# A change to a kernel

A Trainium2 kernel in raw Bass. Each change is traced through the code before it is run; then its result is given, and at the end why.

## The inputs

The reference program's inputs, by name, type and shape:

~~~text
r_dense_t: float32 [512, 256]
ids: int32 [512, 26]
tbl_0: float32 [1250, 64]
tbl_1: float32 [1000, 64]
tbl_2: float32 [12500, 64]
tbl_3: float32 [1000, 64]
tbl_4: float32 [1250, 64]
tbl_5: float32 [125000, 64]
tbl_6: float32 [1000, 64]
tbl_7: float32 [1000, 64]
tbl_8: float32 [1250, 64]
tbl_9: float32 [1250, 64]
tbl_10: float32 [125000, 64]
tbl_11: float32 [1250, 64]
tbl_12: float32 [1250, 64]
tbl_13: float32 [125000, 64]
tbl_14: float32 [12500, 64]
tbl_15: float32 [12500, 64]
tbl_16: float32 [1000, 64]
tbl_17: float32 [12500, 64]
tbl_18: float32 [1000, 64]
tbl_19: float32 [1000, 64]
tbl_20: float32 [12500, 64]
tbl_21: float32 [1000, 64]
tbl_22: float32 [12500, 64]
tbl_23: float32 [12500, 64]
tbl_24: float32 [1250, 64]
tbl_25: float32 [1250, 64]
W_top1: float32 [768, 512]
b_top1: float32 [512]
W_top2: float32 [512, 256]
b_top2: float32 [256]
W_top3: float32 [256, 1]
L0_rec_Wd: float32 [128, 256]
L0_rec_gd: float32 [128]
L0_rec_bd: float32 [128]
L0_rec_Ws: float32 [128, 64]
L0_rec_gs: float32 [128]
L0_rec_bs: float32 [128]
L0_rec_Wsi: float32 [32, 26]
L0_rec_gsi: float32 [32]
L0_rec_bsi: float32 [32]
L0_rec_Wl: float32 [512, 528]
L0_rec_gl: float32 [512]
L0_rec_bl: float32 [512]
~~~

## The kernel

This version passes the check below.

~~~python
from contextlib import ExitStack
import numpy as np
import concourse.bass as bass
from concourse import mybir
ALU = mybir.AluOpType
ACT = mybir.ActivationFunctionType
AX = mybir.AxisListType
F32 = mybir.dt.float32
BF16 = mybir.dt.bfloat16
I32 = mybir.dt.int32
P = 128
EPS = 1e-5
B = 512
NT = 26
D = 64
E = 128
PR = 32
NI = PR + 1
DD = 256
MD = 512
USED = 384
H1, H2 = 512, 256
TILES = B // P
CH = NT * P // P
PAIRS = CH // 2
PERIOD = CH // 2
SPC = 6
SPB = 512 // PR
BANKS = P // SPB
J, G = 4, P // 4
IW = PR + 2
NZ = IW - 1
QA, QB = 4, 9
SUM_SLOT = divmod(1, QB)
DENSE_SUM_SLOT = divmod(NZ, QB)
CONST_SLOT = divmod(NZ + 1, QB)
GZ = 8
ZSTEPS = G // GZ
PARTS = 3
LAG_TURN, LAG_EMBED, LAG_PROJECT, LAG_NORM_BANK, LAG_Z, LAG_COPY_Z = 0, 1, 3, 4, 5, 6
LAG_INTERACT, LAG_NORM_OUT, LAG_TURN_OUT = (7, 8, 9), 9, 10
LAG_LAYER_1, LAG_LAYER_2 = (11, 12), 13
DENSE_AT = (1, 3, 5)
FOLD_AT = 6
DK, HK, ZK = DD // P, H1 // P, USED // P
CONSTS = {"ws": 2 * E, "gs": E, "wsi_t": PR, "part_masks": 2 * PARTS, "bs": E, "eye": P, "gd": 1, "bd": 1,
          "gsi_p": 1, "gsi_q": QB, "bsi_col": P, "gl": ZK, "bl": ZK, "b1": HK, "b2": H2 // P, "w3": H2 // P}
VOCAB = [1250, 1000, 12500, 1000, 1250, 125000, 1000, 1000, 1250, 1250, 125000, 1250, 1250,
         125000, 12500, 12500, 1000, 12500, 1000, 1000, 12500, 1000, 12500, 12500, 1250, 1250]
def chunk_samples(c):
    return P * c // NT, (P * c + P - 1) // NT
def bank_pieces(k):
    half, kb = divmod(k, BANKS // 2)
    pieces = []
    for c in range(PERIOD):
        s0, s1 = chunk_samples(c)
        a, b = max(s0, SPB * kb), min(s1, SPB * kb + SPB - 1)
        if a <= b:
            pieces.append((half * PERIOD + c, a - s0, a - SPB * kb, b - a + 1))
    return pieces
def bank_after(u):
    return [k for k in range(BANKS) if bank_pieces(k)[-1][0] // 2 == u]
def z_after(u):
    return [k // 2 for k in bank_after(u) if k % 2]
def lagged(i, t, lag, own, before):
    if t >= lag:
        return [(i, t - lag)] if own else []
    return [(i - 1, t - lag + PAIRS)] if before else []
def behind(tile, n, depth):
    return not (isinstance(tile, int) and n < depth)
def build(nc, rows_at, tables, consts, wsi_blocks, dense, wl_slots, bsi_fold, w1, w2, y_out):
    with ExitStack() as ctx:
        def sb(name, shape, dt=F32):
            return ctx.enter_context(nc.sbuf_tensor(name, shape, dt))
        def psum(name, shape):
            return ctx.enter_context(nc.psum_tensor(name, shape, F32))
        def sem(name):
            return ctx.enter_context(nc.semaphore(name))
        consts_sb = sb("consts_sb", [P, sum(CONSTS.values())])
        def const(name, rows=P):
            names = list(CONSTS)
            at = sum(CONSTS[k] for k in names[:names.index(name)])
            return consts_sb[0:rows, at:at + CONSTS[name]]
        eye_sb = const("eye")
        ws_raw = const("ws").rearrange("p (r e) -> p r e", r=2)
        gs_sb, bs_sb = const("gs"), const("bs", PARTS * PARTS)
        wsit_raw, masks_sb = const("wsi_t", NT), const("part_masks", PARTS * PARTS)
        gd_sb, bd_sb, gl_sb, bl_sb = const("gd"), const("bd"), const("gl"), const("bl")
        gsi_p_sb, gsi_q_sb = const("gsi_p"), const("gsi_q")
        bsi_col_sb = const("bsi_col", PR)
        b1_sb, b2_sb, w3_sb = const("b1"), const("b2"), const("w3")
        rows_sb = sb("rows_sb", [P, 2, TILES * CH], I32)
        row_index = sb("row_index", [P, (TILES + 1) * CH], I32)
        tile_index = sb("tile_index", [P, CH], I32)
        ws_mean = sb("ws_mean", [P, 2])
        ws_c = sb("ws_c", [P, 2, E])
        wsi_raw = sb("wsi_raw", [P, PERIOD * SPC, PR])
        wsi_mean = sb("wsi_mean", [P, PERIOD * SPC])
        wsi_c = sb("wsi_c", [P, PERIOD * SPC, PR])
        wsit_mean = sb("wsit_mean", [NT, 1])
        wsit_c = sb("wsit_c", [NT, PR])
        ones_sb = sb("ones_sb", [NT, PARTS * PARTS])
        sc_sb = sb("sc_sb", [PARTS * PARTS, PR])
        bs_parts = sb("bs_parts", [PARTS * PARTS, E], BF16)
        sc_parts = sb("sc_parts", [PARTS * PARTS, PR], BF16)
        split_hi = sb("split_hi", [PARTS * PARTS, 2, PARTS, E], BF16)
        split_f = sb("split_f", [PARTS * PARTS, 2, 4, E])
        gsi_pq = sb("gsi_pq", [P, QB])
        bsi_fold_sb = sb("bsi_fold_sb", [P, QB, P])
        sum_raw = sb("sum_raw", [PR, MD])
        ones_e = sb("ones_e", [P, PR])
        dense_sum = sb("dense_sum", [P, TILES, J, G])
        wl_sb = sb("wl_sb", [P, QB, MD])
        w1_sb = sb("w1_sb", [P, ZK + DK, H1])
        w2_sb = sb("w2_sb", [P, HK, H2])
        eps_sb = sb("eps_sb", [P, 1])
        dense_wd = sb("dense_wd", [P, DK, B + E])
        dense_sb, wd_sb = dense_wd[:, :, 0:B], dense_wd[:, :, B:B + E]
        x_stats = sb("x_stats", [P, TILES, 6])
        x_mv = sb("x_mv", [P, TILES, 2])
        x_std = sb("x_std", [P, TILES])
        x_rstd = sb("x_rstd", [P, TILES])
        x_hat = sb("x_hat", [P, TILES, E])
        x_t = sb("x_t", [P, TILES, G, J])
        emb = sb("emb", [P, CH, D])
        emb_t = sb("emb_t", [P, PAIRS, P])
        sq_junk = sb("sq_junk", [P, 2, E])
        y_var = sb("y_var", [P, CH])
        y_std = sb("y_std", [P, CH])
        y_rstd = sb("y_rstd", [P, CH])
        y_norm = sb("y_norm", [P, CH, E])
        proj_sq = sb("proj_sq", [P, 2, SPB * PR])
        p_var = sb("p_var", [P, BANKS, SPB])
        p_std = sb("p_std", [P, BANKS, SPB])
        p_rstd = sb("p_rstd", [P, BANKS, SPB])
        items = sb("items", [P, P, IW])
        z_jp = sb("z_jp", [P, QA, G, QB])
        z_qp = sb("z_qp", [P, J, G, QB])
        o_stats = sb("o_stats", [P, 6])
        o_mv = sb("o_mv", [P, 2])
        o_std = sb("o_std", [P, 1])
        o_rstd = sb("o_rstd", [P, 1])
        o_hat = sb("o_hat", [P, USED])
        z_t = sb("z_t", [P, ZK, P])
        h1_t = sb("h1_t", [P, HK, P])
        h2_t = sb("h2_t", [P, H2 // P, P])
        y_sb = sb("y_sb", [1, TILES, G, J])
        ps_t = [psum(f"ps_t{r}", [P, P]) for r in range(2)]
        ps_y = [psum(f"ps_y{r}", [P, 2, E]) for r in range(2)]
        ps_p = [psum(f"ps_p{r}", [P, SPB * PR]) for r in range(2)]
        ps_z = psum("ps_z", [P, 512])
        ps_m = psum("ps_m", [P, 512])
        rows_loaded = sem("rows_loaded")
        consts_loaded = sem("consts_loaded")
        wsi_loaded = sem("wsi_loaded")
        x_loaded = sem("x_loaded")
        wl_loaded = sem("wl_loaded")
        top_loaded = sem("top_loaded")
        index_ready = sem("index_ready")
        dve_prep = sem("dve_prep")
        weights_ready = sem("weights_ready")
        sc_summed = sem("sc_summed")
        x_projected = sem("x_projected")
        x_std_ready = sem("x_std_ready")
        x_stats_ready = sem("x_stats_ready")
        x_hat_ready = sem("x_hat_ready")
        x_counted = sem("x_counted")
        x_rstd_ready = sem("x_rstd_ready")
        x_turned = sem("x_turned")
        x_ready = sem("x_ready")
        gathered = [sem(f"gathered{c}") for c in range(CH)]
        pair_turned = sem("pair_turned")
        pair_copied = sem("pair_copied")
        pair_embedded = sem("pair_embedded")
        y_squared = sem("y_squared")
        y_std_ready = sem("y_std_ready")
        y_rstd_ready = sem("y_rstd_ready")
        y_normed = sem("y_normed")
        bank_projected = sem("bank_projected")
        bank_squared = sem("bank_squared")
        p_var_ready = sem("p_var_ready")
        p_std_ready = sem("p_std_ready")
        p_rstd_ready = sem("p_rstd_ready")
        p_hat_ready = sem("p_hat_ready")
        dense_summed = sem("dense_summed")
        sums_folded = sem("sums_folded")
        const_folded = sem("const_folded")
        sum_raw_ready = sem("sum_raw_ready")
        wl_ready = sem("wl_ready")
        z_ready = sem("z_ready")
        z_copied = sem("z_copied")
        z_moved = sem("z_moved")
        wl_scaled = sem("wl_scaled")
        sums_taken = sem("sums_taken")
        x_summed = sem("x_summed")
        z_regrouped = sem("z_regrouped")
        m_free = sem("m_free")
        o_ready = sem("o_ready")
        o_stats_ready = sem("o_stats_ready")
        o_mv_ready = sem("o_mv_ready")
        o_std_ready = sem("o_std_ready")
        o_rstd_ready = sem("o_rstd_ready")
        o_hat_ready = sem("o_hat_ready")
        o_turned = sem("o_turned")
        z_t_ready = sem("z_t_ready")
        h1_summed = sem("h1_summed")
        h1_ready = sem("h1_ready")
        h2_summed = sem("h2_summed")
        h2_ready = sem("h2_ready")
        y_summed = sem("y_summed")
        y_stored = sem("y_stored")
        DS_ROWS = slice(PR * DENSE_SUM_SLOT[0], PR * DENSE_SUM_SLOT[0] + PR)
        HALVES = ((0, 7), (7, PAIRS))
        block = ctx.enter_context(nc.Block())
        @block.sync
        def _(sp):
            sp.dma_start(rows_sb[:], rows_at).then_inc(rows_loaded, 16)
            sp.dma_start(consts_sb[:], consts).then_inc(consts_loaded, 16)
            sp.dma_start(wsi_raw[:].rearrange("p a b -> p (a b)"), wsi_blocks).then_inc(wsi_loaded, 16)
            sp.dma_start(dense_wd[:], dense).then_inc(x_loaded, 16)
            sp.dma_start(wl_sb[:], wl_slots).then_inc(wl_loaded, 16)
            sp.dma_start(bsi_fold_sb[:], bsi_fold).then_inc(wl_loaded, 16)
            sp.dma_start(w1_sb[:], w1).then_inc(top_loaded, 16)
            sp.dma_start(w2_sb[:], w2).then_inc(top_loaded, 16)
            sp.wait_ge(m_free, TILES + 1)
            sp.dma_start(y_out, y_sb[:].rearrange("p a b c -> p (a b c)")).then_inc(y_stored, 16)
            sp.wait_ge(y_stored, 16)
        @block.gpsimd
        def _(pool):
            halves = pool.alloc_register("halves")
            pool.reg_mov(halves, 1)
            def gather():
                for c in range(CH):
                    for half, (lo, hi) in enumerate(HALVES):
                        if c == 2 * lo:
                            pool.wait_ge(index_ready, halves)
                            pool.reg_add(halves, halves, 1)
                    pool.indirect_dma_start(
                        out=emb[:, c, :], out_offset=None, in_=tables,
                        in_offset=bass.IndirectOffsetOnAxis(
                            ap=tile_index[:, c:c + 1], axis=0),
                    ).then_inc(gathered[c], 16)
            with pool.Fori(0, TILES):
                gather()
        @block.scalar
        def _(act):
            def std_dense():
                act.wait_ge(x_stats_ready, TILES)
                nc.scalar.activation(x_std[:].rearrange("p (t a) -> p t a", a=1), x_mv[:, :, 1:2], ACT.Sqrt,
                                     bias=eps_sb[:, 0:1]).then_inc(x_std_ready, 1)
            def scale_dense():
                act.wait_ge(x_turned, 1)
                for t in range(TILES):
                    nc.scalar.activation(x_t[:, t].rearrange("p g j -> p j g"),
                                         ps_z[:, t * P:(t + 1) * P].rearrange("p (j g) -> p j g", j=J),
                                         ACT.Identity, bias=bd_sb[:, 0:1], scale=gd_sb[:, 0:1]
                                         ).then_inc(x_ready, 1)
            def copy_pair(i, t):
                n = PAIRS * i + t
                act.wait_ge(pair_turned, n + 1)
                if behind(i, t, 4):
                    act.wait_ge(pair_embedded, n - 3)
                nc.scalar.copy(emb_t[:, t, :], ps_t[t % 2][:]).then_inc(pair_copied, 1)
            def square_pair(i, t):
                n = PAIRS * i + t
                act.wait_ge(pair_embedded, n + 1)
                for r in range(2):
                    nc.scalar.activation(sq_junk[:, r, :], ps_y[t % 2][:, r, :], ACT.Square,
                                         scale=float(E) ** -0.5,
                                         accum_out=y_var[:, 2 * t + r:2 * t + r + 1]
                                         ).then_inc(y_squared, 1)
                act.wait_ge(y_squared, 2 * n + 2)
                if behind(i, t, 4):
                    act.wait_ge(y_rstd_ready, n - 3)
                nc.scalar.activation(y_std[:, 2 * t:2 * t + 2], y_var[:, 2 * t:2 * t + 2], ACT.Sqrt,
                                     bias=eps_sb[:, 0:1]).then_inc(y_std_ready, 1)
            def square_bank(i, k):
                m = BANKS * i + k
                act.wait_ge(bank_projected, m + 1)
                if behind(i, k, 2):
                    act.wait_ge(p_var_ready, m - 1)
                nc.scalar.activation(proj_sq[:, k % 2, :], ps_p[k % 2][:], ACT.Square,
                                     scale=float(PR) ** -0.5).then_inc(bank_squared, 1)
            def std_bank(i, k):
                m = BANKS * i + k
                act.wait_ge(p_var_ready, m + 1)
                if behind(i, k, 4):
                    act.wait_ge(p_rstd_ready, m - 3)
                nc.scalar.activation(p_std[:, k, :], p_var[:, k, :], ACT.Sqrt,
                                     bias=eps_sb[:, 0:1]).then_inc(p_std_ready, 1)
            def std_out(i):
                act.wait_ge(o_mv_ready, i + 1)
                nc.scalar.activation(o_std[:], o_mv[:, 1:2], ACT.Sqrt,
                                     bias=eps_sb[:, 0:1]).then_inc(o_std_ready, 1)
            def scale_z(i):
                act.wait_ge(o_turned, i + 1)
                for c in range(ZK):
                    nc.scalar.activation(z_t[:, c, :], ps_m[:, c * P:(c + 1) * P], ACT.Identity,
                                         bias=bl_sb[:, c:c + 1], scale=gl_sb[:, c:c + 1]
                                         ).then_inc(z_t_ready, 1)
            def relu_1(i):
                act.wait_ge(h1_summed, i + 1)
                for c in range(HK):
                    nc.scalar.activation(h1_t[:, c, :], ps_m[:, c * P:(c + 1) * P], ACT.Relu,
                                         bias=b1_sb[:, c:c + 1]).then_inc(h1_ready, 1)
            def relu_2(i):
                act.wait_ge(h2_summed, i + 1)
                for c in range(H2 // P):
                    nc.scalar.activation(h2_t[:, c, :], ps_m[:, c * P:(c + 1) * P], ACT.Relu,
                                         bias=b2_sb[:, c:c + 1]).then_inc(h2_ready, 1)
            def copy_y(i):
                act.wait_ge(y_summed, i + 1)
                nc.scalar.copy(y_sb[0:1, bass.ds(i, 1)].rearrange("p a g j -> p a j g"),
                               ps_m[0:1, 0:P].rearrange("p (a j g) -> p a j g", a=1, j=J)
                               ).then_inc(m_free, 1)
            def step(i, t, own, before):
                for tile, u in lagged(i, t, LAG_TURN, own, before):
                    copy_pair(tile, u)
                for tile, u in lagged(i, t, LAG_EMBED, own, before):
                    square_pair(tile, u)
                for tile, u in lagged(i, t, LAG_NORM_BANK, own, before):
                    for k in bank_after(u):
                        std_bank(tile, k)
                for tile, u in lagged(i, t, LAG_PROJECT, own, before):
                    for k in bank_after(u):
                        square_bank(tile, k)
                for lag, work in ((LAG_NORM_OUT, std_out), (LAG_TURN_OUT, scale_z), (LAG_LAYER_1[-1], relu_1),
                                  (LAG_LAYER_2, relu_2), (LAG_LAYER_2, copy_y)):
                    for tile, u in lagged(i, t, lag, own, before):
                        if u == PAIRS - 1:
                            work(tile)
            act.wait_ge(weights_ready, 1)
            for t in range(PAIRS):
                step(0, t, True, False)
                if t == DENSE_AT[0]:
                    std_dense()
                if t == DENSE_AT[1]:
                    scale_dense()
            with act.Fori(1, TILES) as i:
                for t in range(PAIRS):
                    step(i, t, True, True)
            for t in range(PAIRS):
                step(TILES, t, False, True)
        @block.vector
        def _(dve):
            chain = [0]
            def link(ins):
                chain[0] += 1
                ins.then_inc(dve_prep, 1)
                dve.wait_ge(dve_prep, chain[0])
            dve.wait_ge(rows_loaded, 16)
            nc.vector.memset(row_index[:, TILES * CH:], 0)
            link(nc.vector.tensor_tensor(row_index[:, 0:TILES * CH], rows_sb[:, 0, :], rows_sb[:, 1, :], ALU.add))
            nc.vector.tensor_copy(tile_index[:], row_index[:, 0:CH]).then_inc(index_ready, len(HALVES))
            nc.vector.memset(z_jp[:, QA - 1, :, NZ - (QA - 1) * QB:QB], 1.0)
            nc.vector.memset(items[:, :, 1], 1.0)
            nc.vector.memset(ones_e[:], 1.0)
            nc.vector.memset(ones_sb[:], 1.0)
            link(nc.vector.memset(eps_sb[:], EPS))
            dve.wait_ge(consts_loaded, 16)
            link(nc.vector.tensor_reduce(ws_mean[:], ws_raw[:], AX.X, ALU.add))
            link(nc.vector.tensor_scalar(ws_mean[:], ws_mean[:], 1.0 / E, None, ALU.mult))
            link(nc.vector.tensor_tensor(ws_c[:], ws_raw[:],
                                         ws_mean[:].rearrange("p (a b) -> p a b", b=1).broadcast_to([P, 2, E]),
                                         ALU.subtract))
            link(nc.vector.tensor_reduce(wsit_mean[:], wsit_raw[:], AX.X, ALU.add))
            link(nc.vector.tensor_scalar(wsit_mean[:], wsit_mean[:], 1.0 / PR, None, ALU.mult))
            link(nc.vector.tensor_scalar(wsit_c[:], wsit_raw[:], wsit_mean[:, 0:1], None, ALU.subtract))
            nc.vector.tensor_copy(wsit_mean[:], wsit_mean[:]).then_inc(weights_ready, 1)
            dve.wait_ge(wsi_loaded, 16)
            link(nc.vector.tensor_reduce(wsi_mean[:], wsi_raw[:], AX.X, ALU.add))
            link(nc.vector.tensor_scalar(wsi_mean[:], wsi_mean[:], 1.0 / PR, None, ALU.mult))
            link(nc.vector.tensor_tensor(wsi_c[:], wsi_raw[:],
                                         wsi_mean[:].rearrange("p (a b) -> p a b", b=1).broadcast_to(
                                             [P, PERIOD * SPC, PR]), ALU.subtract))
            dve.wait_ge(sc_summed, 1)
            nc.vector.tensor_copy(sc_sb[:], ps_m[0:PARTS * PARTS, 0:PR]).then_inc(m_free, 1)
            dve.wait_ge(m_free, 1)
            for side, (src, dst, n) in enumerate(((bs_sb, bs_parts, E), (sc_sb, sc_parts, PR))):
                rest = src[:, 0:n]
                total = None
                for q in range(PARTS):
                    hi = split_hi[:, side, q, 0:n]
                    link(nc.vector.tensor_copy(hi, rest))
                    if q < PARTS - 1:
                        link(nc.vector.tensor_tensor(split_f[:, side, q, 0:n], rest, hi, ALU.subtract))
                        rest = split_f[:, side, q, 0:n]
                    mask = masks_sb[:, PARTS * side + q:PARTS * side + q + 1]
                    into = dst[:, 0:n] if q == PARTS - 1 else split_f[:, side, 2 + q, 0:n]
                    if total is None:
                        link(nc.vector.tensor_scalar(into, hi, mask, None, ALU.mult))
                    else:
                        link(nc.vector.scalar_tensor_tensor(out=into, in0=hi, scalar=mask, in1=total,
                                                            op0=ALU.mult, op1=ALU.add))
                    total = into
            nc.vector.tensor_copy(wsit_mean[:], wsit_mean[:]).then_inc(weights_ready, 1)
            def dense_stats():
                dve.wait_ge(x_projected, 1)
                for t in range(TILES):
                    nc.vector.bn_stats(x_stats[:, t, :], ps_m[:, t * E:(t + 1) * E]).then_inc(x_counted, 1)
                for t in range(TILES):
                    dve.wait_ge(x_counted, t + 1)
                    nc.vector.bn_aggr(x_mv[:, t, :], x_stats[:, t, :]).then_inc(x_stats_ready, 1)
            def dense_norm():
                dve.wait_ge(x_std_ready, 1)
                nc.vector.reciprocal(x_rstd[:], x_std[:]).then_inc(x_rstd_ready, 1)
                dve.wait_ge(x_rstd_ready, 1)
                for t in range(TILES):
                    nc.vector.tensor_scalar(x_hat[:, t, :], ps_m[:, t * E:(t + 1) * E], x_mv[:, t, 0:1],
                                            x_rstd[:, t:t + 1], ALU.subtract, ALU.mult).then_inc(x_hat_ready, 1)
            def sum_dense():
                dve.wait_ge(dense_summed, 1)
                nc.vector.tensor_copy(dense_sum[DS_ROWS].rearrange("p t j g -> p (t j g)"), ps_z[DS_ROWS]
                                      ).then_inc(x_summed, 1)
                dve.wait_ge(x_summed, 1)
            def scale_wl(qb):
                if qb == 0:
                    dve.wait_ge(wl_loaded, 32)
                    link(nc.vector.tensor_scalar(gsi_pq[:], gsi_q_sb[:], gsi_p_sb[:, 0:1], None, ALU.mult))
                    link(nc.vector.tensor_scalar(bsi_col_sb[:], bsi_col_sb[:], float(E) / 2, None, ALU.mult))
                    dve.wait_ge(sums_folded, 1)
                    nc.vector.tensor_copy(sum_raw[:], ps_m[0:PR, :]).then_inc(sum_raw_ready, 1)
                nc.vector.tensor_scalar(wl_sb[:, qb, :], wl_sb[:, qb, :], gsi_pq[:, qb:qb + 1], None,
                                        ALU.mult).then_inc(wl_scaled, 1)
            def finish_wl():
                dve.wait_ge(wl_scaled, QB)
                dve.wait_ge(sum_raw_ready, 1)
                (qa, qb) = SUM_SLOT
                nc.vector.tensor_scalar(wl_sb[PR * qa:PR * qa + PR, qb, :], sum_raw[:], gsi_p_sb[0:PR, 0:1],
                                        None, ALU.mult)
                nc.vector.tensor_copy(wl_sb[DS_ROWS, DENSE_SUM_SLOT[1], :], ps_m[DS_ROWS]
                                      ).then_inc(sums_taken, 1)
                dve.wait_ge(const_folded, 1)
                nc.vector.tensor_copy(wl_sb[DS_ROWS, CONST_SLOT[1], :], ps_m[DS_ROWS]).then_inc(wl_ready, 1)
            def norm_pair(i, t):
                n = PAIRS * i + t
                dve.wait_ge(y_std_ready, n + 1)
                nc.vector.reciprocal(y_rstd[:, 2 * t:2 * t + 2], y_std[:, 2 * t:2 * t + 2]
                                     ).then_inc(y_rstd_ready, 1)
                dve.wait_ge(y_rstd_ready, n + 1)
                if t >= 8:
                    dve.wait_ge(bank_projected, BANKS * i + 1)
                elif behind(i, t, PAIRS):
                    reader = max(k for k in range(BANKS) if bank_pieces(k)[0][0] <= 2 * t + 1)
                    dve.wait_ge(bank_projected, BANKS * (i - 1) + reader + 1)
                for r in range(2):
                    c = 2 * t + r
                    nc.vector.scalar_tensor_tensor(out=y_norm[:, c, :], in0=ps_y[t % 2][:, r, :],
                                                   scalar=y_rstd[:, c:c + 1], in1=gs_sb[:],
                                                   op0=ALU.mult, op1=ALU.mult).then_inc(y_normed, 1)
            def sum_bank(i, k):
                m = BANKS * i + k
                dve.wait_ge(bank_squared, m + 1)
                if behind(i, k, 4):
                    dve.wait_ge(p_std_ready, m - 3)
                nc.vector.tensor_reduce(p_var[:, k, :],
                                        proj_sq[:, k % 2, :].rearrange("p (s q) -> p s q", q=PR),
                                        AX.X, ALU.add).then_inc(p_var_ready, 1)
            def norm_bank(i, k):
                m = BANKS * i + k
                dve.wait_ge(p_std_ready, m + 1)
                nc.vector.reciprocal(p_rstd[:, k, :], p_std[:, k, :]).then_inc(p_rstd_ready, 1)
                s = k // 2
                if s >= ZSTEPS // 2:
                    dve.wait_ge(z_ready, ZSTEPS * i + 1)
                elif behind(i, s, ZSTEPS):
                    dve.wait_ge(z_ready, ZSTEPS * (i - 1) + s + 1)
                if k % 2 == 0:
                    nc.vector.tensor_copy(
                        items[:, k * SPB:(k + 2) * SPB, 0],
                        x_t[:, bass.ds(i, 1), s * GZ:(s + 1) * GZ].rearrange("p a g j -> p (a g j)"))
                dve.wait_ge(p_rstd_ready, m + 1)
                nc.vector.tensor_tensor(
                    items[:, k * SPB:(k + 1) * SPB, 2:IW], ps_p[k % 2][:].rearrange("p (s q) -> p s q", q=PR),
                    p_rstd[:, k, :].rearrange("p (s q) -> p s q", q=1).broadcast_to([P, SPB, PR]),
                    ALU.mult).then_inc(p_hat_ready, 1)
            def copy_z(i, s):
                dve.wait_ge(z_ready, ZSTEPS * i + s + 1)
                if s == 0 and behind(i, s, ZSTEPS):
                    dve.wait_ge(z_regrouped, i)
                z = ps_z[:, 0:GZ * NZ].rearrange("p (g q) -> p g q", q=NZ)
                full = (QA - 1) * QB
                nc.vector.tensor_copy(z_jp[:, 0:QA - 1, s * GZ:(s + 1) * GZ, :],
                                      z[:, :, 0:full].rearrange("p g (a b) -> p a g b", b=QB))
                nc.vector.tensor_copy(z_jp[:, QA - 1, s * GZ:(s + 1) * GZ, 0:NZ - full],
                                      z[:, :, full:NZ]).then_inc(z_copied, 1)
            def regroup_z(i):
                dve.wait_ge(z_copied, ZSTEPS * (i + 1))
                for j in range(J):
                    for qa in range(QA):
                        nc.vector.tensor_copy(z_qp[PR * qa:PR * qa + PR, j, :, :],
                                              z_jp[PR * j:PR * j + PR, qa, :, :]).then_inc(z_moved, 1)
                dve.wait_ge(z_moved, J * QA * (i + 1))
                nc.vector.tensor_copy(z_qp[DS_ROWS, :, :, DENSE_SUM_SLOT[1]],
                                      dense_sum[DS_ROWS, bass.ds(i, 1)].rearrange("p a j g -> p (a j) g")
                                      ).then_inc(z_regrouped, 1)
            def norm_out(i):
                dve.wait_ge(o_ready, i + 1)
                nc.vector.bn_stats(o_stats[:], ps_m[:]).then_inc(o_stats_ready, 1)
                counted = i + 1 if isinstance(i, int) else dve.snap(i + 1)
                dve.wait_ge(o_stats_ready, 1)
                dve.wait_ge(o_stats_ready, counted)
                nc.vector.bn_aggr(o_mv[:], o_stats[:]).then_inc(o_mv_ready, 1)
                dve.wait_ge(o_std_ready, i + 1)
                nc.vector.reciprocal(o_rstd[:], o_std[:]).then_inc(o_rstd_ready, 1)
                dve.wait_ge(o_rstd_ready, i + 1)
                nc.vector.tensor_scalar(o_hat[:], ps_m[:, 0:USED], o_mv[:, 0:1], o_rstd[:, 0:1],
                                        ALU.subtract, ALU.mult).then_inc(o_hat_ready, 1)
            def renew_index(i, half):
                lo, hi = HALVES[half]
                dve.wait_ge(pair_turned, PAIRS * i + hi)
                nc.vector.tensor_copy(tile_index[:, 2 * lo:2 * hi],
                                      row_index[:, bass.ds((i + 1) * CH + 2 * lo, 2 * (hi - lo))]
                                      ).then_inc(index_ready, 1)
            def step(i, t, own, before):
                for tile, u in lagged(i, t, LAG_EMBED, own, before):
                    for half, (lo, hi) in enumerate(HALVES):
                        if u == hi - 1:
                            renew_index(tile, half)
                    norm_pair(tile, u)
                for tile, u in lagged(i, t, LAG_COPY_Z, own, before):
                    for s in z_after(u):
                        copy_z(tile, s)
                    if u == PAIRS - 1:
                        regroup_z(tile)
                for tile, u in lagged(i, t, LAG_NORM_BANK, own, before):
                    for k in bank_after(u):
                        norm_bank(tile, k)
                for tile, u in lagged(i, t, LAG_PROJECT, own, before):
                    for k in bank_after(u):
                        sum_bank(tile, k)
                for tile, u in lagged(i, t, LAG_NORM_OUT, own, before):
                    if u == PAIRS - 1:
                        norm_out(tile)
            for t in range(PAIRS):
                if t == LAG_NORM_BANK + 1:
                    dve.wait_ge(x_ready, TILES)
                step(0, t, True, False)
                if t == DENSE_AT[0]:
                    dense_stats()
                if t == DENSE_AT[1] - 1:
                    dense_norm()
                if t == DENSE_AT[2]:
                    sum_dense()
                if t >= FOLD_AT + 5:
                    for qb in range(5 * (t - FOLD_AT - 5), min(QB, 5 * (t - FOLD_AT - 4))):
                        scale_wl(qb)
            finish_wl()
            with dve.Fori(1, TILES) as i:
                for t in range(PAIRS):
                    step(i, t, True, True)
            for t in range(PAIRS):
                step(TILES, t, False, True)
        @block.tensor
        def _(pe):
            pe.wait_ge(weights_ready, 1)
            nc.tensor.matmul(ps_m[0:PARTS * PARTS, 0:PR], ones_sb[:], wsit_c[:],
                             start=True, stop=True).then_inc(sc_summed, 1)
            def project_dense():
                pe.wait_ge(x_loaded, 16)
                pe.wait_ge(m_free, 1)
                for t in range(TILES):
                    for c in range(DK):
                        mm = nc.tensor.matmul(ps_m[:, t * E:(t + 1) * E], dense_sb[:, c, t * P:(t + 1) * P],
                                              wd_sb[:, c, :], start=(c == 0), stop=(c == DK - 1))
                mm.then_inc(x_projected, 1)
            def turn_dense():
                pe.wait_ge(x_hat_ready, TILES)
                for t in range(TILES):
                    mm = nc.tensor.transpose(ps_z[:, t * P:(t + 1) * P], x_hat[:, t, :], eye_sb[:])
                mm.then_inc(x_turned, 1)
            def sum_dense():
                pe.wait_ge(x_ready, TILES)
                nc.tensor.matmul(ps_z[DS_ROWS], ones_e[:], x_t[:].rearrange("p t g j -> p t j g"),
                                 start=True, stop=True).then_inc(dense_summed, 1)
            def turn_pair(i, t):
                n = PAIRS * i + t
                for c in (2 * t, 2 * t + 1):
                    pe.wait_ge(gathered[c], 16 * (i + 1))
                if behind(i, t, 2):
                    pe.wait_ge(pair_copied, n if t == 0 else n - 1)
                nc.tensor.transpose(ps_t[t % 2][:], emb[:, 2 * t:2 * t + 2, :].rearrange("p a b -> p (a b)"),
                                    eye_sb[:]).then_inc(pair_turned, 1)
            def embed_pair(i, t):
                n = PAIRS * i + t
                pe.wait_ge(pair_copied, n + 1)
                if behind(i, t, 2):
                    pe.wait_ge(y_normed, 2 * (n if t == 0 else n - 1))
                nc.tensor.matmul(ps_y[t % 2][:], emb_t[:, t, :], ws_c[:], start=True, stop=True
                                 ).then_inc(pair_embedded, 1)
            def project_bank(i, k):
                m = BANKS * i + k
                pieces = bank_pieces(k)
                pe.wait_ge(y_normed, CH * i + pieces[-1][0] + 1)
                if behind(i, k, 2):
                    pe.wait_ge(p_hat_ready, m - 1)
                out = ps_p[k % 2][:].rearrange("p (s q) -> p s q", q=PR)
                nc.tensor.matmul(out, bs_parts[:], sc_parts[:].rearrange("p (s q) -> p s q", s=1).broadcast_to(
                    [PARTS * PARTS, SPB, PR]), start=True, stop=True, skip_group_check=True)
                for c, b0, o0, nb in pieces:
                    mm = nc.tensor.matmul(out[:, o0:o0 + nb, :], y_norm[:, c, :],
                                          wsi_c[:, SPC * (c % PERIOD) + b0:SPC * (c % PERIOD) + b0 + nb, :],
                                          start=False, stop=True, skip_group_check=True)
                mm.then_inc(bank_projected, 1)
            def z_step(i, s):
                pe.wait_ge(p_hat_ready, BANKS * i + 2 * s + 2)
                if behind(i, s, 1):
                    pe.wait_ge(z_copied, ZSTEPS * i + s)
                for g in range(GZ):
                    for j in range(J):
                        b = J * (s * GZ + g) + j
                        mm = nc.tensor.matmul(ps_z[PR * j:PR * j + PR, g * NZ:(g + 1) * NZ],
                                              items[:, b, 2:IW], items[:, b, 0:NZ], start=True, stop=True)
                mm.then_inc(z_ready, 1)
            def fold_sums(qb):
                if qb == 0:
                    pe.wait_ge(wl_loaded, 32)
                mm = nc.tensor.matmul(ps_m[:], bsi_fold_sb[:, qb, :], wl_sb[:, qb, :],
                                      start=(qb == 0), stop=(qb == QB - 1))
                if qb == QB - 1:
                    mm.then_inc(sums_folded, 1)
            def fold_const():
                pe.wait_ge(sums_taken, 1)
                nc.tensor.matmul(ps_m[:], bsi_col_sb[:], sum_raw[:], start=True, stop=True
                                 ).then_inc(const_folded, 1)
            def interact(i, part):
                if part == 0:
                    pe.wait_ge(z_regrouped, i + 1)
                    pe.wait_ge(m_free, i + 1)
                n = QB // len(LAG_INTERACT)
                for q in range(n * part, n * part + n):
                    mm = nc.tensor.matmul(ps_m[:], z_qp[:, :, :, q].rearrange("p j g -> p (j g)"),
                                          wl_sb[:, q, :], start=(q == 0), stop=(q == QB - 1))
                if q == QB - 1:
                    mm.then_inc(o_ready, 1)
            def turn_out(i):
                pe.wait_ge(o_hat_ready, i + 1)
                for c in range(ZK):
                    mm = nc.tensor.transpose(ps_m[:, c * P:(c + 1) * P], o_hat[:, c * P:(c + 1) * P], eye_sb[:])
                mm.then_inc(o_turned, 1)
            def layer_1(i, part):
                if part == 0:
                    pe.wait_ge(z_t_ready, ZK * (i + 1))
                n = HK // len(LAG_LAYER_1)
                for m in range(n * part, n * part + n):
                    for c in range(ZK + DK):
                        rhs = z_t[:, c, :] if c < ZK else dense_sb[:, c - ZK, bass.ds(i * P, P)]
                        mm = nc.tensor.matmul(ps_m[:, m * P:(m + 1) * P], w1_sb[:, c, m * P:(m + 1) * P], rhs,
                                              start=(c == 0), stop=(c == ZK + DK - 1))
                if m == HK - 1:
                    mm.then_inc(h1_summed, 1)
            def layer_2(i):
                pe.wait_ge(h1_ready, HK * (i + 1))
                for m in range(H2 // P):
                    for c in range(HK):
                        mm = nc.tensor.matmul(ps_m[:, m * P:(m + 1) * P], w2_sb[:, c, m * P:(m + 1) * P],
                                              h1_t[:, c, :], start=(c == 0), stop=(c == HK - 1))
                mm.then_inc(h2_summed, 1)
            def layer_3(i):
                pe.wait_ge(h2_ready, H2 // P * (i + 1))
                for c in range(H2 // P):
                    mm = nc.tensor.matmul(ps_m[0:1, 0:P], w3_sb[:, c:c + 1], h2_t[:, c, :],
                                          start=(c == 0), stop=(c == H2 // P - 1))
                mm.then_inc(y_summed, 1)
            def step(i, t, own, before):
                for tile, u in lagged(i, t, LAG_TURN, own, before):
                    turn_pair(tile, u)
                for tile, u in lagged(i, t, LAG_EMBED, own, before):
                    embed_pair(tile, u)
                for tile, u in lagged(i, t, LAG_LAYER_2, own, before):
                    if u == PAIRS - 1:
                        layer_2(tile)
                for part, lag in enumerate(LAG_INTERACT):
                    for tile, u in lagged(i, t, lag, own, before):
                        if u == PAIRS - 1:
                            interact(tile, part)
                for tile, u in lagged(i, t, LAG_Z, own, before):
                    for s in z_after(u):
                        z_step(tile, s)
                for tile, u in lagged(i, t, LAG_PROJECT, own, before):
                    for k in bank_after(u):
                        project_bank(tile, k)
                for tile, u in lagged(i, t, LAG_TURN_OUT, own, before):
                    if u == PAIRS - 1:
                        turn_out(tile)
                for part, lag in enumerate(LAG_LAYER_1):
                    for tile, u in lagged(i, t, lag, own, before):
                        if u == PAIRS - 1:
                            layer_1(tile, part)
                for tile, u in lagged(i, t, LAG_LAYER_2, own, before):
                    if u == PAIRS - 1:
                        layer_3(tile)
            for t in range(PAIRS):
                if t == LAG_PROJECT + 1:
                    pe.wait_ge(weights_ready, 2)
                if t == LAG_Z + 3:
                    pe.wait_ge(x_summed, 1)
                step(0, t, True, False)
                if t == DENSE_AT[0] - 1:
                    project_dense()
                if t == DENSE_AT[1]:
                    turn_dense()
                if t == DENSE_AT[2]:
                    sum_dense()
                if t >= FOLD_AT:
                    for qb in range(2 * (t - FOLD_AT), min(QB, 2 * (t - FOLD_AT + 1))):
                        fold_sums(qb)
            fold_const()
            pe.wait_ge(wl_ready, 1)
            pe.wait_ge(top_loaded, 32)
            with pe.Fori(1, TILES) as i:
                for t in range(PAIRS):
                    step(i, t, True, True)
            for t in range(PAIRS):
                step(TILES, t, False, True)
def kernel(**inputs):
    import concourse.bacc as bacc
    from concourse.bass_utils import run_bass_kernel_spmd
    a = {k: np.asarray(v) for k, v in inputs.items()}
    arrays = {}
    base = np.concatenate([[0], np.cumsum(VOCAB)[:-1]]).astype(np.int32)
    rows = np.stack([a["ids"].reshape(-1), np.tile(base, B)])
    arrays["rows_at"] = np.ascontiguousarray(rows.reshape(2, TILES * CH, P).transpose(2, 0, 1))
    arrays["tables"] = np.concatenate([a[f"tbl_{t}"] for t in range(NT)], axis=0)
    consts = {}
    dense = a["r_dense_t"].T.reshape(DK, P, TILES, G, J).transpose(1, 0, 2, 4, 3)
    def k_major(w, k):
        return np.ascontiguousarray(w.reshape(k, P, -1).transpose(1, 0, 2))
    dense = np.concatenate([dense.reshape(P, DK, B), k_major(a["L0_rec_Wd"].T, DK)], axis=2)
    consts["gd"], consts["bd"] = a["L0_rec_gd"], a["L0_rec_bd"]
    consts["ws"] = np.zeros((2, D, 2, E), np.float32)
    for r in range(2):
        consts["ws"][r, :, r] = a["L0_rec_Ws"].T
    consts["gs"] = np.tile(a["L0_rec_gs"], (P, 1))
    consts["bs"] = np.tile(a["L0_rec_bs"], (PARTS * PARTS, 1))
    wsi_t = np.ascontiguousarray(a["L0_rec_Wsi"].T)
    blocks = np.zeros((P, PERIOD, SPC, PR), np.float32)
    for c in range(PERIOD):
        for r in range(P):
            sample, table = divmod(P * c + r, NT)
            blocks[r, c, sample - chunk_samples(c)[0]] = wsi_t[table]
    arrays["wsi_blocks"] = blocks.reshape(P, -1)
    arrays["dense"] = dense
    consts["wsi_t"] = wsi_t
    gsi, bsi, wl_t = a["L0_rec_gsi"], a["L0_rec_bsi"], a["L0_rec_Wl"].T
    slots = np.zeros((QA * QB, PR, MD), np.float32)
    gsi_q = np.ones((QA * QB, PR), np.float32)
    fold = np.zeros((QA * QB, PR, P), np.float32)
    dense_row = PR * DENSE_SUM_SLOT[0]
    for n, (hi, lo) in enumerate(zip(*np.tril_indices(NI, k=-1))):
        p, slot = hi - 1, lo + 1 if lo else 0
        slots[slot, p] = wl_t[n]
        if lo:
            fold[slot, p, p] = bsi[lo - 1]
            fold[slot, p, lo - 1] = bsi[p]
        else:
            fold[slot, p, dense_row] = bsi[p]
    for q in range(PR - 1):
        gsi_q[q + 2] = gsi[q]
    consts["gsi_p"] = np.ascontiguousarray(np.tile(gsi, QA).reshape(P, 1))
    consts["gsi_q"] = np.ascontiguousarray(gsi_q.reshape(QA, QB, PR).transpose(0, 2, 1)).reshape(P, QB)
    consts["bsi_col"] = np.zeros((PR, P), np.float32)
    consts["bsi_col"][:, dense_row] = bsi
    bsi_fold = np.ascontiguousarray(fold.reshape(QA, QB, PR, P).transpose(0, 2, 1, 3)
                                              ).reshape(P, QB, P)
    slots = slots.reshape(QA, QB, PR, MD).transpose(0, 2, 1, 3)
    arrays["wl_slots"] = np.ascontiguousarray(slots).reshape(P, QB, MD)
    arrays["bsi_fold"] = bsi_fold
    consts["gl"] = np.ascontiguousarray(a["L0_rec_gl"][:USED].reshape(ZK, P).T)
    consts["bl"] = np.ascontiguousarray(a["L0_rec_bl"][:USED].reshape(ZK, P).T)
    w1 = a["W_top1"]
    arrays["w1"] = k_major(np.concatenate([w1[:USED], w1[MD:]], axis=0), ZK + DK)
    consts["b1"] = np.ascontiguousarray(a["b_top1"].reshape(HK, P).T)
    arrays["w2"] = k_major(a["W_top2"], HK)
    consts["b2"] = np.ascontiguousarray(a["b_top2"].reshape(H2 // P, P).T)
    consts["w3"] = np.ascontiguousarray(a["W_top3"].reshape(H2 // P, P).T)
    consts["eye"] = np.eye(P, dtype=np.float32)
    masks = np.zeros((PARTS * PARTS, 2 * PARTS), np.float32)
    for r in range(PARTS * PARTS):
        masks[r, r // PARTS] = 1
        masks[r, PARTS + r % PARTS] = 1
    consts["part_masks"] = masks
    packed = {}
    for name, width in CONSTS.items():
        part = np.asarray(consts[name]).reshape(-1, width)
        packed[name] = np.zeros((P, width), np.float32)
        packed[name][:len(part)] = part
    arrays["consts"] = np.concatenate(list(packed.values()), axis=1)
    order = ("rows_at", "tables", "consts", "wsi_blocks", "dense", "wl_slots", "bsi_fold", "w1", "w2")
    arrays = {name: arrays[name] for name in order}
    nc = bacc.Bacc("TRN2", target_bir_lowering=False, num_devices=1)
    args = [nc.dram_tensor(f"in_{k}", v.shape, mybir.dt.from_np(v.dtype), kind="ExternalInput").ap()
            for k, v in arrays.items()]
    y_out = nc.dram_tensor("y_out", (1, B), F32, kind="ExternalOutput").ap()
    build(nc, *args, y_out)
    r = run_bass_kernel_spmd(nc, [{f"in_{k}": v for k, v in arrays.items()}], core_ids=[0])
    return r.results[0]["y_out"].reshape(B, 1)
~~~

## The check

Each version is built for the chip and then run in the instruction-level simulator with its race detector on. The run must end, and the outputs must be finite and agree with the reference within bounds. A version can fail by a data race, a semaphore race, a deadlock, NaN or inf, wrong values, a read of memory that it has not written, or a refusal by the build. The simulator fills memory that was never written with NaN and refuses most reads of bytes that still belong to an earlier tile.

## Change 1, to the kernel above

~~~diff
--- before.py
+++ after.py
@@ -37,8 +37,8 @@
 GZ = 8
 ZSTEPS = G // GZ
 PARTS = 3
-LAG_TURN, LAG_EMBED, LAG_PROJECT, LAG_NORM_BANK, LAG_Z, LAG_COPY_Z = 0, 1, 3, 4, 5, 6
-LAG_INTERACT, LAG_NORM_OUT, LAG_TURN_OUT = (7, 8, 9), 9, 10
+LAG_TURN, LAG_EMBED, LAG_PROJECT, LAG_SUM_BANK, LAG_NORM_BANK, LAG_Z, LAG_COPY_Z = 0, 1, 3, 4, 5, 6, 7
+LAG_INTERACT, LAG_NORM_OUT, LAG_TURN_OUT = (8, 9), 9, 10
 LAG_LAYER_1, LAG_LAYER_2 = (11, 12), 13
 DENSE_AT = (1, 3, 5)
 FOLD_AT = 6
@@ -218,6 +218,7 @@
             sp.dma_start(consts_sb[:], consts).then_inc(consts_loaded, 16)
             sp.dma_start(wsi_raw[:].rearrange("p a b -> p (a b)"), wsi_blocks).then_inc(wsi_loaded, 16)
             sp.dma_start(dense_wd[:], dense).then_inc(x_loaded, 16)
+            sp.wait_ge(pair_turned, 2)
             sp.dma_start(wl_sb[:], wl_slots).then_inc(wl_loaded, 16)
             sp.dma_start(bsi_fold_sb[:], bsi_fold).then_inc(wl_loaded, 16)
             sp.dma_start(w1_sb[:], w1).then_inc(top_loaded, 16)
@@ -321,7 +322,7 @@
                 for tile, u in lagged(i, t, LAG_NORM_BANK, own, before):
                     for k in bank_after(u):
                         std_bank(tile, k)
-                for tile, u in lagged(i, t, LAG_PROJECT, own, before):
+                for tile, u in lagged(i, t, LAG_SUM_BANK, own, before):
                     for k in bank_after(u):
                         square_bank(tile, k)
                 for lag, work in ((LAG_NORM_OUT, std_out), (LAG_TURN_OUT, scale_z), (LAG_LAYER_1[-1], relu_1),
@@ -477,22 +478,24 @@
             def copy_z(i, s):
                 dve.wait_ge(z_ready, ZSTEPS * i + s + 1)
                 if s == 0 and behind(i, s, ZSTEPS):
-                    dve.wait_ge(z_regrouped, i)
+                    dve.wait_ge(z_regrouped, 2 * i)
                 z = ps_z[:, 0:GZ * NZ].rearrange("p (g q) -> p g q", q=NZ)
                 full = (QA - 1) * QB
                 nc.vector.tensor_copy(z_jp[:, 0:QA - 1, s * GZ:(s + 1) * GZ, :],
                                       z[:, :, 0:full].rearrange("p g (a b) -> p a g b", b=QB))
                 nc.vector.tensor_copy(z_jp[:, QA - 1, s * GZ:(s + 1) * GZ, 0:NZ - full],
                                       z[:, :, full:NZ]).then_inc(z_copied, 1)
-            def regroup_z(i):
-                dve.wait_ge(z_copied, ZSTEPS * (i + 1))
+            def regroup_z(i, half):
+                groups = slice(half * G // 2, (half + 1) * G // 2)
+                dve.wait_ge(z_copied, ZSTEPS * i + ZSTEPS // 2 * (half + 1))
                 for j in range(J):
                     for qa in range(QA):
-                        nc.vector.tensor_copy(z_qp[PR * qa:PR * qa + PR, j, :, :],
-                                              z_jp[PR * j:PR * j + PR, qa, :, :]).then_inc(z_moved, 1)
-                dve.wait_ge(z_moved, J * QA * (i + 1))
-                nc.vector.tensor_copy(z_qp[DS_ROWS, :, :, DENSE_SUM_SLOT[1]],
-                                      dense_sum[DS_ROWS, bass.ds(i, 1)].rearrange("p a j g -> p (a j) g")
+                        nc.vector.tensor_copy(z_qp[PR * qa:PR * qa + PR, j, groups, :],
+                                              z_jp[PR * j:PR * j + PR, qa, groups, :]
+                                              ).then_inc(z_moved, 1)
+                dve.wait_ge(z_moved, J * QA * (2 * i + half + 1))
+                nc.vector.tensor_copy(z_qp[DS_ROWS, :, groups, DENSE_SUM_SLOT[1]],
+                                      dense_sum[DS_ROWS, bass.ds(i, 1), :, groups].rearrange("p a j g -> p (a j) g")
                                       ).then_inc(z_regrouped, 1)
             def norm_out(i):
                 dve.wait_ge(o_ready, i + 1)
@@ -521,12 +524,12 @@
                 for tile, u in lagged(i, t, LAG_COPY_Z, own, before):
                     for s in z_after(u):
                         copy_z(tile, s)
-                    if u == PAIRS - 1:
-                        regroup_z(tile)
+                        if s % 2:
+                            regroup_z(tile, s // 2)
                 for tile, u in lagged(i, t, LAG_NORM_BANK, own, before):
                     for k in bank_after(u):
                         norm_bank(tile, k)
-                for tile, u in lagged(i, t, LAG_PROJECT, own, before):
+                for tile, u in lagged(i, t, LAG_SUM_BANK, own, before):
                     for k in bank_after(u):
                         sum_bank(tile, k)
                 for tile, u in lagged(i, t, LAG_NORM_OUT, own, before):
@@ -625,10 +628,10 @@
                                  ).then_inc(const_folded, 1)
             def interact(i, part):
                 if part == 0:
-                    pe.wait_ge(z_regrouped, i + 1)
+                    pe.wait_ge(z_regrouped, 2 * (i + 1))
                     pe.wait_ge(m_free, i + 1)
-                n = QB // len(LAG_INTERACT)
-                for q in range(n * part, n * part + n):
+                n = -(-QB // len(LAG_INTERACT))
+                for q in range(n * part, min(n * part + n, QB)):
                     mm = nc.tensor.matmul(ps_m[:], z_qp[:, :, :, q].rearrange("p j g -> p (j g)"),
                                           wl_sb[:, q, :], start=(q == 0), stop=(q == QB - 1))
                 if q == QB - 1:
@@ -670,16 +673,16 @@
                 for tile, u in lagged(i, t, LAG_LAYER_2, own, before):
                     if u == PAIRS - 1:
                         layer_2(tile)
-                for part, lag in enumerate(LAG_INTERACT):
-                    for tile, u in lagged(i, t, lag, own, before):
-                        if u == PAIRS - 1:
-                            interact(tile, part)
                 for tile, u in lagged(i, t, LAG_Z, own, before):
                     for s in z_after(u):
                         z_step(tile, s)
                 for tile, u in lagged(i, t, LAG_PROJECT, own, before):
                     for k in bank_after(u):
                         project_bank(tile, k)
+                for part, lag in enumerate(LAG_INTERACT):
+                    for tile, u in lagged(i, t, lag, own, before):
+                        if u == PAIRS - 1:
+                            interact(tile, part)
                 for tile, u in lagged(i, t, LAG_TURN_OUT, own, before):
                     if u == PAIRS - 1:
                         turn_out(tile)
~~~

### Trace

1. The hunks, in order.
- Lags: PROJECT 3, new SUM_BANK 4, NORM_BANK 4→5, Z 5→6, COPY_Z 6→7; interact runs in two parts, at lags 8 and 9.
- SP: `sp.wait_ge(pair_turned, 2)` before the wl, bsi_fold, w1 and w2 loads.
- ACT: `square_bank` moves to LAG_SUM_BANK.
- DVE `copy_z`: waits `z_regrouped` at 2 * i.
- DVE `regroup_z(i, half)`: z_jp to z_qp by halves of 16 groups; z_copied, z_moved and z_regrouped counts change; dense_sum is sliced.
- DVE step: regroup after odd s; `sum_bank` moves to LAG_SUM_BANK.
- PE `interact`: waits 2 * (i + 1), parts by ceiling.
- PE step: interact is issued after z_step and project_bank.

2. Constants and schedule. TILES=4, CH=26, PAIRS=13, BANKS=8, ZSTEPS=4. Last chunks of banks 0..7 are 3, 6, 9, 12, 16, 19, 22, 25, so u = 1, 3, 4, 6, 8, 9, 11, 12. z_after gives s0 at u=3, s1 at 6, s2 at 9, s3 at 12. Step numbers counted from the tile's own start (13 = next tile's t=0):
- project: 4, 6, 7, 9, 11, 12, 14, 15.
- square and sum: 5, 7, 8, 10, 12, 13, 15, 16.
- std and norm: 6, 8, 9, 11, 13, 14, 16, 17.
- z: 9, 12, 15, 18. copy_z: 10, 13, 16, 19.
- regroup half 0: 13; half 1: 19. Interact: 20, 21; norm_out 21; turn_out 22.

3. Are there seven names for seven values? `0, 1, 3, 4, 5, 6, 7` unpacks in order, so yes. Three guards are derived from the lags. `t == LAG_NORM_BANK + 1` is t=6, and norm of bank 0 is at 6. `t == LAG_Z + 3` is t=9, and z s0 is at 9, so `x_summed` is still waited for before ps_z is overwritten. `LAG_PROJECT + 1` is unchanged. These close.

4. SP wait. Could it starve PE? `pair_turned` reaches 2 after turn_pair in PE steps 0 and 1. Before that, PE waits for weights_ready 1, sc work, gathered[0..3], x_loaded and m_free 1. Those rest on rows, consts, wsi and dense loads, all issued above the new wait. The first user of wl_loaded is `fold_sums(0)` after step 6; top_loaded is waited for after the prologue. There is no cycle. Only PE increments pair_turned, in order, so no other increment can meet the wait.

5. The ps_p ring: does the longer hold of a bank deadlock project_bank? It waits `p_hat_ready` at m - 1, that is norm of bank m-2.
- k2 at 7 needs norm k0 at 6; k3 at 9 needs k1 at 8; k4 at 11 needs k2 at 9; k5 at 12 needs k3 at 11; k6 at 14 needs k4 at 13; k7 at 15 needs k5 at 14.
- Next tile: k0 at 17 needs old k6 at 16; k1 at 19 needs old k7 at 17.
Every supplier is in an earlier step. ACT reads ps_p in square, then `sum_bank` waits for bank_squared, std for p_var, and norm for p_std; so the DVE read of that bank follows the ACT read and the next PE write follows p_hat. No PSUM conflict.

6. ACT against DVE within one step. DVE runs norm_pair, copy_z, norm_bank, sum_bank, norm_out; ACT runs copy_pair, square_pair, std_bank, square_bank, std_out. norm_bank in step j needs std_bank in step j, which needs sum_bank in step j-1. sum_bank in step j needs square_bank in step j, which needs project in step j-1. `square_bank` waits p_var_ready m-1 (bank m-2): k2 at 8 needs sum k0 at 5; k3 at 10 needs k1 at 7. The depth-4 waits on p_std and p_rstd refer to banks many steps back, such as std k4 at 13 against reciprocal k0 at 6. No cycle.

7. The z ring. z_step waits p_hat_ready 8i+2s+2: s0 at 9 needs k1 (8), s1 at 12 needs k3 (11), s2 at 15 needs k5 (14), s3 at 18 needs k7 (17). It also waits for the previous copy: 12 after 10, 15 after 13, 18 after 16, next s0 at 22 after 19. The items buffer: norm k4 now falls at step 13, in the following trip as tile i-1; s=2 takes `z_ready >= ZSTEPS * i + 1`, with tile 0 giving 1, not a negative value. Banks 0 to 3 stay in the tile's own trip and wait for the same s of the prior tile. In the epilogue, tile 3 is an int, but only k≥4, s≥1 remain there, and every skip by `behind` concerns smaller indices; copy_z s0 (step 10) is not in the epilogue. It closes.

8. Counts of the split regroup. z_copied rises once per s. Half 0 waits 4i+2, after s0 and s1, which fill groups 0..15; half 1 waits 4i+4. Groups are 0:16 and 16:32. z_moved gets 16 per half: waits 16, 32, then 48, 64, up to 128 for tile 3, half 1. z_regrouped gets 2 per tile; interact waits 2(i+1), and copy_z s0 of tile i waits 2i: at i=1 that is 2, from steps 13 and 19 of tile 0 (t=0 and t=6 of trip 1), before its own step 10. s2 and s3 of tile i come later, so they too follow all earlier reads of z_jp. The ones in z_jp's last three columns come from the startup memset.

9. Could half 0 of tile i overwrite z_qp while `interact(i-1)` reads it? Half 0 runs at DVE step 13 of tile i. interact(i-1) runs at PE t=7 and 8 of tile i. DVE's norm_out(i-1) at t=8 waits `o_ready` i, which the q=8 matmul raises; the Trainium skill's TensorE page says matmuls start and complete in program order, so q=0..8 have finished reading. DVE reaches step 13 only afterwards. The suspicion closes on `dve.wait_ge(o_ready, i + 1)`.

10. Dense slot. z_qp[96:128, :, groups, 6] is [32, 4, 16]. dense_sum[96:128, one tile, :, groups] is [32, 1, 4, 16], regrouped to [32, 4, 16]; the size-1 axis merges with j. The wait on z_moved orders it after the moves of its half. dense_sum is written after step 5 of the prologue and waited for there. The moves have one SBUF input each, with starts at multiples of 32, so no two-input quadrant case arises.

11. Interact parts. n = 5: q 0..4, then 5..8; start at q=0, stop and o_ready at q=8. All nine slots are used once. In between, PE writes other banks only (ps_t, ps_y); `m_free` i+1 covers ps_m from copy_y(i-1) at t=12 of the prior trip.

12. PE reorder. At t=7 project k2 precedes interact part 0, which waits for regroup half 1 at DVE t=6; that step needs PE t=5 and ACT t=6 only. At t=8, norm_out waits for part 1, whose PE step needs no later DVE work; std_out is last in ACT's step. turn_out at t=9 follows z s0 and project k3, whose inputs come from DVE t=8 or earlier. layer_1 at 10 and 11, layer_2 and layer_3 at 12 follow as lagged. Prologue: scale_wl at t=11 waits for sums_folded from PE t=10, whose suppliers are DVE steps up to 8; finish_wl and fold_const exchange sums_taken and const_folded after step 12. No cycle.

13. Weighing. No fault was found. The riskiest access is the earlier write of z_qp by half 0; norm_out's wait on `o_ready` orders it behind the last reader. Remaining doubt lies in the added loop expressions on DVE, for instance `J * QA * (2 * i + half + 1)`, which have the linear form of the earlier ones. The forecast is a pass.

Verdict before the run: it passes the check (chance of passing: 88 in 100).

### Result

The version passed the check.

## Why change 1 passed

A near version failed with a data race:

~~~text
RaceCondition: Single-core race (core 0)
WRITE(z_qp) without proper synchronization with prior op WRITE(z_qp) which is DVE instruction #129, but this WRITE is only synchronized with DVE instructions through #125.
Prior Instruction I-915 : DVE TensorCopy out=[dt.float32@z_qp_set+110592:[[1152, 32], [1, 144]]] in=[dt.float32@z_jp_set+864:[[1152, 32], [1, 144]]] 
Current Instruction I-928 : DVE TensorCopy out=[dt.float32@z_qp_set+110598:[[1152, 32], [288, 4], [9, 16]]] in=[dt.float32@dense_sum_set:R[DVE_tmp_935][[512, 32], [32, 4], [1, 16]]]  update:S[z_regrouped]++1
~~~

From that version to this one:

~~~diff
--- before.py
+++ after.py
@@ -190,4 +190,5 @@
         z_ready = sem("z_ready")
         z_copied = sem("z_copied")
+        z_moved = sem("z_moved")
         wl_scaled = sem("wl_scaled")
         sums_taken = sem("sums_taken")
@@ -486,12 +487,14 @@
                                       z[:, :, full:NZ]).then_inc(z_copied, 1)
             def regroup_z(i, half):
-                gs_ = slice(half * G // 2, (half + 1) * G // 2)
+                groups = slice(half * G // 2, (half + 1) * G // 2)
                 dve.wait_ge(z_copied, ZSTEPS * i + ZSTEPS // 2 * (half + 1))
                 for j in range(J):
                     for qa in range(QA):
-                        nc.vector.tensor_copy(z_qp[PR * qa:PR * qa + PR, j, gs_, :],
-                                              z_jp[PR * j:PR * j + PR, qa, gs_, :])
-                nc.vector.tensor_copy(z_qp[DS_ROWS, :, gs_, DENSE_SUM_SLOT[1]],
-                                      dense_sum[DS_ROWS, bass.ds(i, 1), :, gs_].rearrange("p a j g -> p (a j) g")
+                        nc.vector.tensor_copy(z_qp[PR * qa:PR * qa + PR, j, groups, :],
+                                              z_jp[PR * j:PR * j + PR, qa, groups, :]
+                                              ).then_inc(z_moved, 1)
+                dve.wait_ge(z_moved, J * QA * (2 * i + half + 1))
+                nc.vector.tensor_copy(z_qp[DS_ROWS, :, groups, DENSE_SUM_SLOT[1]],
+                                      dense_sum[DS_ROWS, bass.ds(i, 1), :, groups].rearrange("p a j g -> p (a j) g")
                                       ).then_inc(z_regrouped, 1)
             def norm_out(i):
~~~

Splitting `regroup_z` into halves keeps two overlapping DVE writes: the 16 moves per half fill `z_qp`, and the last copy overwrites slot `DENSE_SUM_SLOT` = (3, 6) in rows 96 to 127. The move with `qa` = 3 first puts the 1.0 of `z_jp`'s memset there; `dense_sum` must land after it. The line that keeps this right is `dve.wait_ge(z_moved, J * QA * (2 * i + half + 1))`: 16 increments per half, waits of 16, 32, and so on to 128.

The near version has neither the `.then_inc(z_moved, 1)` nor that wait. Its message names the pair. Prior I-915 writes `z_qp` at +110592 = 96 × 1152 from `z_jp` at +864 = 3 × 288, so j = 0, qa = 3, first half. Current I-928 writes at +110598, six elements on, and updates `z_regrouped`. It was ordered only through DVE #125, not #129.

The rule behind the message: two DVE writes to the same bytes need a wait or an explicit drain between them. The unchanged kernel already had the wait, once per tile. The VectorE page reports the stale hazard for a same-engine read after write; it does not state this write-after-write case.

The other new risk, half 0 overwriting `z_qp` under `interact(i-1)`, is closed by `dve.wait_ge(o_ready, i + 1)` in the earlier `norm_out`.

The trace in hindsight. The forecast was right. Step 10 decided it: "The wait on z_moved orders it after the moves of its half", with the counts from step 8; step 9 closed the reuse of `z_qp` across tiles. Step 13 ranked half 0's early write as riskiest, while the near version broke at the dense slot.

Step 12 is false in "that step needs PE t=5 and ACT t=6 only". DVE's step t=6 begins with `norm_pair` for u=5, which waits `y_std_ready` from `square_pair` in ACT t=6; that waits `pair_embedded` from `embed_pair` for u=5 in PE t=6. PE t=6 still precedes interact at t=7, so no cycle follows.

The pass settles the doubt about the loop expressions in the simulator; a chip run is not run.

To carry over. When a batch of same-engine copies is split and a later copy overwrites some of their bytes, check that the completion semaphore and its wait are kept and recounted for each part. Check too that the earlier part cannot start before the previous round's reader is known to have finished.
